# Multi-head attention, then tokens routed to eight feed-forward experts

A Trainium2 kernel in raw Bass, and a series of changes to it. Each change is traced through the code, then its result is given.

The kernel runs three phases in turn: layer-norm statistics with expert scores, attention interleaved with the choice of 1024 tokens per expert, and the expert networks with an indirect scatter of the result rows. Each phase queues steps per engine in a `Phase` object, and a plan runs them as a software pipeline in which stage 0 works one iteration ahead, the middle iterations being a hardware loop. Compute steps count on one semaphore per engine and group, and each DMA key has a semaphore of its own; `value` turns a step and an iteration into the count to wait for, and `prev` means the iteration before. In iterations where a stage does not run, `settle` pads the semaphores of its skipped steps, except for gpsimd DMAs and for DMA stages already finished. Most matrix products use high and low parts in three terms, accumulated in PSUM.

## The inputs

The reference program's inputs, by name, type and shape:

~~~text
L0_attn_x: float32 [16, 512, 256]
L0_attn_Wq: float32 [256, 256]
L0_attn_Wk: float32 [256, 256]
L0_attn_Wv: float32 [256, 256]
L0_attn_Wo: float32 [256, 256]
L0_attn_qn_w: float32 [16]
L0_attn_kn_w: float32 [16]
L0_ffn_centroids: float32 [8, 256]
L0_ffn_ln_g: float32 [256]
L0_ffn_ln_b: float32 [256]
L0_ffn_w1: float32 [8, 256, 1024]
L0_ffn_b1: float32 [8, 1024]
L0_ffn_w2: float32 [8, 1024, 256]
L0_ffn_b2: float32 [8, 256]
~~~

## The kernel

This version passes the check below. Parts that the changes do not touch are left out, as marked.

~~~python
import numpy as np
import concourse.bass as bass
from concourse import mybir
from contextlib import ExitStack
F32 = mybir.dt.float32
F32R = mybir.dt.float32r
BF16 = mybir.dt.bfloat16
I32 = mybir.dt.int32
U32 = mybir.dt.uint32
ALU = mybir.AluOpType
ACT = mybir.ActivationFunctionType
AX = mybir.AxisListType
B, N, D = 16, 512, 256
H, DH = 16, 16
E, F = 8, 1024
T = B * N
C = T // E
P = 128
NT = T // P
CH = N // P
KD = D // P
HU = P // DH
NFC = F // P
LN_EPS = 1e-5
RMS_EPS = float(np.finfo(np.float32).eps)
SCALE = DH ** -0.5
ROW_SHIFT, ROWS = 64, 96
SAFE_BOUND = 60.0
BITS = 2
STEPS = 32 // BITS
CAND = 2 ** BITS - 1
class Phase:
    def __init__(self, nc, name, ctx, last_stage):
        self.nc, self.name, self.ctx, self.last = nc, name, ctx, last_stage
        self.queue, self.where, self.sems, self.per = {}, {}, {}, {}
        self.first = {}
        self.apart = set()
    def sem(self, name):
        if name not in self.sems:
            self.sems[name] = self.ctx.enter_context(self.nc.semaphore(f"{self.name}_{name}"))
            self.per[name] = 0
        return name
    def op(self, eng, fn, after=(), key=None, stage=1, group=""):
        if key is not None:
            s = self.sem(f"{eng}{group}")
            self.per[s] += 1
            assert key not in self.where, key
            self.where[key] = (s, self.per[s])
        self.queue.setdefault(eng, []).append((fn, tuple(after), key, stage, group, 1))
    def dma(self, eng, fns, after=(), key=None, stage=1, group=""):
        s = self.sem("dma_" + "_".join(map(str, key)) if isinstance(key, tuple) else f"dma_{key}")
        self.per[s] += 16 * len(fns)
        self.where[key] = (s, self.per[s])
        if eng == "gpsimd":
            self.first[s] = stage - 1
        def issue(e, it):
            for f in fns:
                f(e, it).then_inc(self.sems[s], 16)
            return None
        self.queue.setdefault(eng, []).append((issue, tuple(after), key, stage, group, 16 * len(fns)))
    def value(self, step, it):
        s, k = self.where[step]
        return self.sems[s], (it - self.first.get(s, -1)) * self.per[s] + k
    def wait(self, e, after, it, apart):
        for a in after:
            back = 0
            if a[0] == "prev":
                back, a = 1, a[1]
            if back and isinstance(it, int) and self.value(a, it - back)[1] <= 0:
                continue
            e.wait_ge(*self.value(a, it - back))
            if apart and not isinstance(it, int):
                e.nop(nofuse=True)
    def body(self, eng, e, it, stages, groups):
        skipped = {}
        waited = {}
        def settle():
            for s, n in skipped.items():
                e.drain()
                e.sem_inc(self.sems[s], n)
            skipped.clear()
        for fn, after, key, stage, group, n in self.queue.get(eng, []):
            if stage not in stages or group not in groups:
                name = self.where[key][0] if key else ""
                over = not key or name in self.first or (name.startswith("dma_") and stage < min(stages))
                if not over and group in groups:
                    s = self.where[key][0]
                    skipped[s] = skipped.get(s, 0) + n
                continue
            settle()
            need = []
            for a in after:
                back, b = (1, a[1]) if a[0] == "prev" else (0, a)
                if b not in self.where:
                    raise KeyError(b)
                s, k = self.where[b]
                if waited.get(s, (-9, 0)) < (-back, k):
                    waited[s] = (-back, k)
                    need.append(a)
            self.wait(e, need, it, eng in ("gpsimd", "sync") or key in self.apart)
            ins = fn(e, it)
            if key is not None and ins is not None:
                ins.then_inc(self.sems[self.where[key][0]], 1)
        settle()
def run_phase(nc, phase, engines, plan):
    with nc.Block() as block:
        for eng in engines:
            def program(e, eng=eng):
                for its, stages, groups in plan:
                    if isinstance(its, int):
                        phase.body(eng, e, its, stages, groups)
                    elif any(x[3] in stages and x[4] in groups for x in phase.queue.get(eng, [])):
                        with e.Fori(its[0], its[1]) as it:
                            phase.body(eng, e, it, stages, groups)
            getattr(block, eng)(program)
def build(nc, a, out):
    x_rows = a["x"].rearrange("b n d -> (b n) d")
    x_batch = a["x"].rearrange("b (c p) d -> b p c d", p=P)
    attn_dram = nc.dram_tensor("attn_rows", (T, D), F32, kind="Internal").ap()
    order_dram = nc.dram_tensor("order", (T, 1), I32, kind="Internal").ap()
    parts_dram = nc.dram_tensor("parts", (2, 2, 2, P, N), F32, kind="Internal").ap()
    shift_dram = nc.dram_tensor("shifts", (2, HU * CH, P), F32, kind="Internal").ap()
    with ExitStack() as top:
        def sb(name, shape, dt, ctx=top):
            return ctx.enter_context(nc.sbuf_tensor(name, shape, dt))
        k = {}
        k["ident"] = sb("ident", [P, P], F32)
        k["gain"] = sb("gain", [P, KD], F32)
        k["offset"] = sb("offset", [P, KD], F32)
        k["eps_ln"] = sb("eps_ln", [P, CH], F32)
        k["half"] = sb("half", [P, CH], F32)
        k["mean"] = sb("mean", [P, NT], F32)
        k["rstd"] = sb("rstd", [P, NT], F32)
        k["tokens"] = sb("tokens", [P, NT], I32)
        k["slot_i"] = sb("slot_i", [P, NT], I32)
        with ExitStack() as mid:
            k["scores"] = sb("scores", [P, E, NT], F32, mid)
            statistics_and_scores(nc, a, x_batch, k)
            attention_and_routing(nc, a, x_batch, attn_dram, order_dram, parts_dram, shift_dram, k)
        experts(nc, a, x_rows, attn_dram, order_dram, out, k)
def layer_norm_steps(ph, tag, src, sem_src, stats, aggr, veps, rstd, k, dst, stage, free_dst=(), free_aggr=()):
    def stat(e, it):
        for c in range(CH):
            ins = e.bn_stats(stats[:, c, :], src[:, c, :])
        return ins
    ph.op("vector", stat, sem_src, (tag, "stat"), stage)
    def agg(e, it):
        for c in range(CH):
            ins = e.bn_aggr(aggr[:, c, :], stats[:, c, :])
        return ins
# ... lines 151 to 156 left out
    def scale(e, it):
        for c in range(CH):
            ins = e.tensor_scalar(dst[:, c, :], src[:, c, :], aggr[:, c, 0:1], rstd[:, c:c + 1],
                                  ALU.subtract, ALU.mult)
        return ins
    ph.op("vector", scale, [(tag, "rstd"), *free_dst], (tag, "out"), stage)
def statistics_and_scores(nc, a, x_batch, k):
    with ExitStack() as ctx:
        def sb(name, shape, dt):
            return ctx.enter_context(nc.sbuf_tensor(name, shape, dt))
# ... lines 167 to 174 left out
        turned = [[ctx.enter_context(nc.psum_tensor(f"s_t{r}{d}", [P, N], F32)) for d in range(KD)]
                  for r in range(2)]
        score = [ctx.enter_context(nc.psum_tensor(f"s_s{r}", [P, CH, E], F32)) for r in range(2)]
        s_const, s_pool = (ctx.enter_context(nc.semaphore(n)) for n in ("s_const", "s_pool"))
        with nc.Block() as block:
            @block.sync
            def _(e):
                loads = [(k["ident"][:, :], a["ident"]), (k["gain"][:, :], a["ln_g"]),
                         (k["offset"][:, :], a["ln_b"]), (k["tokens"][:, :], a["tokens"]),
                         (cent[:, :, :], a["centroids"])]
                for dst, src in loads:
                    e.dma_start(dst, src).then_inc(s_const, 16)
                e.wait_ge(s_const, 16 * len(loads))
            @block.gpsimd
            def _(e):
                e.memset(k["eps_ln"][:, :], LN_EPS)
                e.memset(k["half"][:, :], -0.5).then_inc(s_pool, 1)
                e.wait_ge(s_pool, 1)
        ph = Phase(nc, "s", ctx, 1)
        for r in range(2):
            def b(it, ahead=0, r=r):
                return 2 * (it + ahead) + r
# ... lines 197 to 203 left out
            def keep(e, it, rs=rs, mv=mv, b=b):
                e.tensor_copy(k["rstd"][:, bass.ds(CH * b(it), CH)], rs[:, :])
                return e.tensor_copy(k["mean"][:, bass.ds(CH * b(it), CH)], mv[:, :, 0])
# ... lines 207 to 210 left out
                def turn(e, it, r=r, d=d):
                    for c in range(CH):
                        ins = e.transpose(turned[r][d][:, c * P:(c + 1) * P],
                                          z[r][:, c, d * P:(d + 1) * P], k["ident"][:, :])
                    return ins
# ... lines 216 to 219 left out
            def score_mm(e, it, r=r):
                for c in range(CH):
                    for d in range(KD):
                        ins = e.matmul(score[r][:, c, :], normT[r][:, d, c * P:(c + 1) * P],
                                       cent[:, d, :], start=(d == 0), stop=(d == KD - 1))
                return ins
# ... lines 226 to 230 left out
        run_phase(nc, ph, ["sync", "vector", "gpsimd", "tensor", "scalar"],
                  [(-1, {0}, {""}), ((0, n - 1), {0, 1}, {""}), (n - 1, {1}, {""})])
def split_weights(nc, ctx, block, jobs, raw, sem_load, sem_hi, sem_lo):
    @block.sync
    def _(e):
        for (src, _, _), land in zip(jobs, raw):
            e.dma_start(land[:, :, :], src).then_inc(sem_load, 16)
        e.wait_ge(sem_load, 16 * len(jobs))
    @block.scalar
    def _(e):
        e.preload_act_table_set("natural_log_exp_and_others")
        e.wait_ge(sem_load, 16 * len(jobs))
        for (_, hi, _), land in zip(jobs, raw):
            e.activation(hi[:, :, :], land[:, :, :], ACT.Copy).then_inc(sem_hi, 1)
    @block.vector
    def _(e):
        for i, ((_, hi, lo), land) in enumerate(zip(jobs, raw)):
            e.wait_ge(sem_hi, i + 1)
            e.tensor_tensor(lo[:, :, :], land[:, :, :], hi[:, :, :].bitcast(F32), ALU.subtract).then_inc(sem_lo, 1)
def attention_and_routing(nc, a, x_batch, attn_dram, order_dram, parts_dram, shift_dram, k):
    G = 4
    VW = 32
    with ExitStack() as ctx:
        def sb(name, shape, dt):
            return ctx.enter_context(nc.sbuf_tensor(name, shape, dt))
        def ps(name, shape):
            return ctx.enter_context(nc.psum_tensor(name, shape, F32))
# ... lines 258 to 300 left out
        eq = sb("eq", [P, NT], BF16)
        need = sb("need", [P, 1], F32)
        cols = sb("cols", [P, NT], F32)
        zero = sb("zero", [P, NT], F32)
        csum = sb("csum", [P, NT], F32)
        rank = sb("rank", [P, NT], F32)
        tie = sb("tie", [P, NT], F32)
        sel = sb("sel", [P, NT], BF16)
        sel_i = sb("sel_i", [P, NT], I32)
        rank2 = sb("rank2", [P, NT], F32)
        slot = sb("slot", [P, NT], F32)
        base = sb("base", [P, 1], F32)
        lowest = sb("lowest", [P, 1], F32)
        S = [ps(f"S{i}", [P, 2, N]) for i in range(2)]
        pv = ps("pv", [P, N])
        W = [ps(f"W{i}", [P, N]) for i in range(2)]
        R = ps("R", [P, N])
        sems = [ctx.enter_context(nc.semaphore(n)) for n in ("a_ld", "a_hi", "a_lo", "a_c", "a_v", "a_t", "a_p", "a_f")]
        s_ld, s_hi, s_lo, s_c, s_v, s_t, s_p, s_f = sems
        with nc.Block() as block:
            jobs = [(a[f"w{n}"], w[n][0], w[n][1]) for n in "qkv"]
            split_weights(nc, ctx, block, jobs, [t[:, 0:KD, :] for t in (xb, xn, o_tok)], s_ld, s_hi, s_lo)
        with nc.Block() as block:
            @block.sync
            def _(e):
                loads = [(wo[:, :, :], a["wo"]), (headsum[:, :], a["headsum"]), (qk_w[:, :], a["qk_w"]),
                         (cand_bits[:, :, :], a["cand_bits"]), (steps_f[:, :], a["steps_f"])]
                for dst, src in loads:
                    e.dma_start(dst, src).then_inc(s_c, 16)
                e.wait_ge(s_c, 16 * len(loads))
            @block.vector
            def _(e):
                done = 0
                for t, val in ((eps_rms, RMS_EPS), (lowest, float(np.finfo(np.float32).min)), (base, 0.0), (slot, 0.0), (zero, 0.0), (ones_h, 1.0)):
                    e.memset(t[:, :], val)
                for u in range(2):
                    e.memset(v[u][:, :, :, :], 1.0)
                    for n in "qk":
                        e.memset(stack[n][u][:, :, :].bitcast(F32), 0.0).then_inc(s_v, 1)
                        done += 1
                e.wait_ge(s_v, done)
                for u in range(2):
                    e.memset(stack["k"][u][ROW_SHIFT:ROW_SHIFT + 2, :, :].bitcast(F32), 1.0)
                e.wait_ge(s_c, 16 * 5)
                e.scalar_tensor_tensor(wq_scale[:, :], qk_w[:, 0:1], SCALE, qk_w[:, 1:2], ALU.mult, ALU.mult).then_inc(s_v, 1)
                e.wait_ge(s_t, 1)
                e.tensor_reduce(flag_f[:, 0:1], R[0:1, 0:P], AX.X, ALU.max, apply_absolute_value=True).then_inc(s_v, 1)
                e.wait_ge(s_v, done + 2)
                e.tensor_scalar(flag[:, :], flag_f[:, 0:1], SAFE_BOUND / DH, None, ALU.is_gt).then_inc(s_v, 1)
            @block.gpsimd
            def _(e):
                e.memset(below[:, :], 1.0).then_inc(s_p, 1)
                e.wait_ge(s_p, 1)
                e.affine_select(out=below[:, :], in_=below[:, :], compare_op=ALU.is_ge, fill=0.0,
                                base=-1, pattern=[[1, P]], channel_multiplier=-1).then_inc(s_p, 1)
            @block.tensor
            def _(e):
                e.wait_ge(s_v, 5)
                e.transpose(R[0:1, 0:P], wq_scale[:, :], k["ident"][:, :]).then_inc(s_t, 1)
        ph = Phase(nc, "a", ctx, 2)
        job_release = []
        def job(fill, after, key, release, stage=1):
            j = len(job_release)
            free = ("prev", job_release_tail[j % 2]) if j < 2 else job_release[j - 2]
            job_release.append(release)
            bank = W[j % 2]
            ph.op("tensor", lambda e, it: fill(e, it, bank), [*after, free], key, stage)
            return bank
        job_release_tail = [("onorm", 1), ("onorm", 2)]
        def batch(it, stage):
            return it + 1 - stage
        def load_x():
            ph.dma("sync", [lambda e, it: e.dma_start(xb[:, :, :], x_batch[batch(it, 0)])],
                   [("prev", ("xn",))], ("x",), 0)
        def norm_x():
            def fn(e, it):
                b = batch(it, 0)
                for c in range(CH):
                    ins = e.tensor_scalar(xn[:, c, :], xb[:, c, :], k["mean"][:, bass.ds(CH * b + c, 1)],
                                          k["rstd"][:, bass.ds(CH * b + c, 1)], ALU.subtract, ALU.mult)
                return ins
            ph.op("vector", fn, [("x",), ("prev", ("xturn", KD - 1))], ("xn",), 0)
        def turn_x(d):
            def fn(e, it, bank):
                for c in range(CH):
                    ins = e.transpose(bank[:, c * P:(c + 1) * P], xn[:, c, d * P:(d + 1) * P], k["ident"][:, :])
                return ins
            bank = job(fn, [("xn",)], ("xturn", d), ("xlo", d), 0)
            ph.op("scalar", lambda e, it: e.activation(xT[0][:, d, :], bank[:, :], ACT.Copy),
                  [("xturn", d), ("vproj", 1)], ("xhi", d), 0)
            ph.op("vector", lambda e, it: e.tensor_tensor(xT[1][:, d, :], bank[:, :], xT[0][:, d, :].bitcast(F32), ALU.subtract),
                  [("xhi", d)], ("xlo", d), 0)
        PRODUCTS = ((0, 0), (0, 1), (1, 0))
        def ready_x(u):
            return [("prev", ("xlo", KD - 1)) if u else ("xlo", KD - 1)]
        def project(n, u, stage):
            def fn(e, it, bank):
                for i, (d, (pw, px)) in enumerate((d, pr) for d in range(KD) for pr in PRODUCTS):
                    ins = e.matmul(bank[:, :], w[n][pw][:, d, u * P:(u + 1) * P], xT[px][:, d, :],
                                   start=(i == 0), stop=(i == KD * len(PRODUCTS) - 1))
                return ins
            bank = job(fn, ready_x(u), (n, "proj", u), (n, "raw", u), stage)
            ph.op("vector", lambda e, it: e.tensor_copy(raw[n][:, :], bank[:, :]), [(n, "proj", u)], (n, "raw", u), stage)
            ph.op("gpsimd", lambda e, it: e.tensor_tensor(sq[n][:, :], raw[n][:, :], raw[n][:, :], ALU.mult),
                  [(n, "raw", u)], (n, "sq", u), stage)
        def rms(n, u, stage):
            bank = job(lambda e, it, bank: e.matmul(bank[:, :], headsum[:, :], sq[n][:, :], start=True, stop=True),
                       [(n, "sq", u)], (n, "ms", u), (n, "ln", u), stage)
            ph.op("scalar", lambda e, it: e.activation(inv[n][:, :], bank[:, :], ACT.Ln, bias=eps_rms[:, 0:1], scale=1.0 / DH),
                  [(n, "ms", u)], (n, "ln", u), stage)
            ph.op("scalar", lambda e, it: e.activation(inv[n][:, :], inv[n][:, :], ACT.Exp, scale=-0.5),
                  [(n, "ln", u)], (n, "inv", u), stage)
        def parts(n, u, stage):
            weight = wq_scale[:, 0:1] if n == "q" else 1.0
            ph.op("vector", lambda e, it: e.scalar_tensor_tensor(full[n][:, :], raw[n][:, :], weight, inv[n][:, :], ALU.mult, ALU.mult),
                  [(n, "inv", u), ("prev", (n, "lo", 0)) if u else (n, "lo", 1)], (n, "full", u), stage)
            out_before = ("prev", (n, "out", 0)) if u else (n, "out", 1)
            ph.op("vector", lambda e, it: e.tensor_copy(part[n][0][:, :], full[n][:, :]),
                  [(n, "full", u), out_before], (n, "hi", u), stage)
            ph.op("gpsimd", lambda e, it: e.tensor_tensor(part[n][1][:, :], full[n][:, :], part[n][0][:, :].bitcast(F32), ALU.subtract),
                  [(n, "hi", u)], (n, "lo", u), stage)
            i = "qk".index(n)
            ph.dma("sync", [lambda e, it, p=p: e.dma_start(parts_dram[u, i, p], part[n][p][:, :].bitcast(F32)) for p in range(2)],
                   [(n, "lo", u), ("prev", (n, "stack", u))], (n, "out", u), stage)
            order = (0, 0, 1) if n == "q" else (0, 1, 0)
            src = parts_dram[u, i].rearrange("s (h d) n -> s d h n", d=DH)
            last = ("qk_done", u)
            free = ("prev", last) if u == 1 or stage else last
            ph.dma("sync", [lambda e, it, r=r, p=p: e.dma_start(stack[n][u][r * DH:(r + 1) * DH, :, :].bitcast(F32), src[p])
                            for r, p in enumerate(order)],
                   [(n, "out", u), free], (n, "stack", u), stage)
        def project_v(u, stage):
            def fn(e, it, bank):
                for c in range(CH):
                    for i, (d, (px, pw)) in enumerate((d, pr) for d in range(KD) for pr in PRODUCTS):
                        ins = e.matmul(bank[:, c * P:(c + 1) * P], xT[px][:, d, c * P:(c + 1) * P],
                                       w["v"][pw][:, d, u * P:(u + 1) * P],
                                       start=(i == 0), stop=(i == KD * len(PRODUCTS) - 1))
                return ins
            bank = job(fn, ready_x(u), ("vproj", u), ("v", u), stage)
            busy = ("prev", ("pv_done", u)) if u == 1 else ("pv_done", u)
            ph.op("vector", lambda e, it: e.tensor_copy(
                v[u][:, :, :, 0:DH], bank[:, :].rearrange("p (c h d) -> p c h d", c=CH, h=HU)),
                [("vproj", u), busy], ("v", u), stage)
        s_g = {n: ctx.enter_context(nc.semaphore(f"g_{n}")) for n in ("mm", "red", "neg", "tp", "sh", "dma")}
        needed = {}
        def shift(u):
            pairs = HU * CH // 2
            def n_of(it):
                return 2 * it + u
            def pe(e, it):
                for i in range(pairs):
# ... lines 453 to 455 left out
                    for c in range(2):
                        ins = e.matmul(S[i % 2][:, c, :], stack["q"][u][0:3 * DH, h, (c0 + c) * P:(c0 + c + 1) * P],
                                       stack["k"][u][0:3 * DH, h, :], start=True, stop=True)
                    ins.then_inc(s_g["mm"], 1)
                e.wait_ge(s_g["neg"], n_of(it) + 1)
# ... lines 461 to 463 left out
            def dve(e, it):
# ... lines 465 to 467 left out
                e.wait_ge(s_g["red"], pairs * n_of(it) + pairs)
                e.tensor_scalar(mx[:, :], mx[:, :], -1.0, None, ALU.mult).then_inc(s_g["neg"], 1)
                e.wait_ge(s_g["tp"], n_of(it) + 1)
                e.tensor_copy(shf[:, :], S[0][0:HU * CH, 0, 0:P]).then_inc(s_g["sh"], 1)
                e.wait_ge(s_g["sh"], 3 * n_of(it) + 1)
                e.tensor_copy(sh[0][:, :], shf[:, :]).then_inc(s_g["sh"], 1)
                e.wait_ge(s_g["sh"], 3 * n_of(it) + 2)
                e.tensor_tensor(sh[1][:, :], shf[:, :], sh[0][:, :].bitcast(F32), ALU.subtract).then_inc(s_g["sh"], 1)
            def sp(e, it):
                e.wait_ge(s_g["sh"], 3 * n_of(it) + 3)
                e.nop(nofuse=True)
                for i in range(2):
                    e.dma_start(shift_dram[i], sh[i][:, :].bitcast(F32)).then_inc(s_g["dma"], 16)
                e.wait_ge(s_g["dma"], 64 * n_of(it) + 32)
                e.nop(nofuse=True)
                for i in range(2):
                    r = ROW_SHIFT + i
                    e.dma_start(stack["q"][u][r:r + 1, :, :].bitcast(F32),
                                shift_dram[i].rearrange("(o h c) q -> o h (c q)", o=1, h=HU)).then_inc(s_g["dma"], 16)
                e.wait_ge(s_g["dma"], 64 * n_of(it) + 64)
                e.nop(nofuse=True)
            def only(eng, fn):
                def run(e, it):
                    with e.If(needed[eng] > 0):
                        fn(e, it)
                    return None
                return run
            before = [("q", "stack", u), ("k", "stack", u)]
            if u == 0:
                before = [("prev", x) for x in before]
            exp_before = ("exp", 3, G - 1) if u else ("prev", ("exp", 7, G - 1))
            ph.op("tensor", only("tensor", pe), [*before, exp_before])
            ph.op("vector", only("vector", dve))
            ph.op("sync", only("sync", sp))
        def heads(s, j):
            u, g, half = s // 4, s % 4 // 2, s % 2
# ... lines 504 to 509 left out
            def fn(e, it):
                for c in range(2):
                    key = 2 * half + c
                    ins = e.matmul(S[j % 2][:, c, :], stack["k"][u][:, h, key * P:(key + 1) * P],
                                   stack["q"][u][:, h, :], start=True, stop=True)
                return ins
# ... lines 516 to 523 left out
            def fn(e, it):
                for j in range(G):
                    ins = e.matmul(pv[VW * j:VW * (j + 1), :], v[u][:, 2 * half + c, G * g + j, :],
                                   prob[s % 2][:, j, c, :], start=(half == 0 and c == 0), stop=(half == 1 and c == 1))
                return ins
# ... lines 529 to 540 left out
            def fn(e, it, bank):
                for c in range(CH):
                    ins = e.transpose(bank[:, c * P:(c + 1) * P], oT[q % 2][:, c * P:(c + 1) * P], k["ident"][:, :])
                return ins
# ... lines 545 to 553 left out
        def turn_o(d):
            def fn(e, it, bank):
                for c in range(CH):
                    ins = e.transpose(bank[:, c * P:(c + 1) * P], o_tok[:, c, d * P:(d + 1) * P], k["ident"][:, :])
                return ins
            bank = job(fn, [("onorm", 3)], ("o2turn", d), ("o2", d), 2)
            ph.op("scalar", lambda e, it: e.activation(oT2[:, d, :], bank[:, :], ACT.Copy),
                  [("o2turn", d), ("prev", ("wo", 1))], ("o2", d), 2)
        def project_o(i):
            def fn(e, it, bank):
                for c in range(2):
                    for d in range(KD):
                        ins = e.matmul(bank[:, c * D:(c + 1) * D], oT2[:, d, (2 * i + c) * P:(2 * i + c + 1) * P],
                                       wo[:, d, :], start=(d == 0), stop=(d == KD - 1))
                return ins
# ... lines 569 to 571 left out
            if i == 1:
                ph.dma("sync", [lambda e, it: e.dma_start(
                    attn_dram.rearrange("(b c p) d -> b p c d", c=CH, p=P)[it - 1], ao[:, :, :])],
                    [("woe", 0), ("woe", 1)], ("attn",), 2)
        def route(fn, eng="vector", after=(), key=None):
            ph.op(eng, fn, after, key, 1, "route")
        def bits_step(i):
# ... lines 579 to 603 left out
            def fn(e, it):
                e.matmul(R[:, NT:2 * NT], below[:, :], src[:, :], start=True, stop=True)
                return e.matmul(R[:, 2 * NT:3 * NT], ones_h[:, :], src[:, :], start=True, stop=True)
# ... lines 607 to 612 left out
        def choose():
# ... lines 614 to 617 left out
            def flags(dst, op):
                return lambda e, it: e.tensor_tensor(dst[:, :], k["scores"][:, bass.ds(it, 1), :].rearrange("p o t -> p (o t)"),
                                                     thr[:, 0:1].bitcast(F32).broadcast_to([P, NT]), op)
            route(flags(gt, ALU.is_gt), after=[("c_th",)], key=("c_gt",))
            route(flags(eq, ALU.is_equal), key=("c_eq",))
            route(lambda e, it: e.tensor_reduce(gt_cnt[:, :], gt[:, :], AX.X, ALU.add), after=[("c_gt",)], key=("c_gc",))
            route(lambda e, it: e.matmul(R[:, 0:1], ones_h[:, :], gt_cnt[:, :], start=True, stop=True), "tensor", [("c_gc",)], ("c_gn",))
            route(lambda e, it: e.tensor_scalar(need[:, :], R[:, 0:1], -1.0, float(C), ALU.mult, ALU.add), after=[("c_gn",)], key=("c_need",))
            ranks(eq, [("c_eq",), ("c_need",)], "tie")
            route(lambda e, it: e.tensor_tensor(rank[:, :], R[:, NT:2 * NT], csum[:, :], ALU.add), after=[("tie", "before")], key=("c_rank",))
            route(lambda e, it: e.scalar_tensor_tensor(tie[:, :], rank[:, :], need[:, 0:1], eq[:, :], ALU.is_lt, ALU.mult),
                  after=[("c_rank",)], key=("c_tie",))
            route(lambda e, it: e.tensor_tensor(sel[:, :], gt[:, :], tie[:, :], ALU.add), after=[("c_tie",)], key=("c_sel",))
            route(lambda e, it: e.tensor_copy(sel_i[:, :], sel[:, :]), after=[("c_sel",)], key=("c_seli",))
        def place():
            ranks(sel, [("c_sel",)], "slot")
            route(lambda e, it: e.tensor_tensor(rank2[:, :], R[:, NT:2 * NT], csum[:, :], ALU.add), after=[("slot", "before")], key=("p_rank",))
            route(lambda e, it: e.scalar_tensor_tensor(rank2[:, :], rank2[:, :], base[:, 0:1], sel[:, :], ALU.add, ALU.mult),
                  after=[("p_rank",)], key=("p_slot",))
            route(lambda e, it: e.tensor_tensor(slot[:, :], slot[:, :], rank2[:, :], ALU.add), after=[("p_slot",)], key=("p_sum",))
            route(lambda e, it: e.tensor_scalar(base[:, :], base[:, :], float(C), None, ALU.add), key=("p_base",))
            ph.apart.add(("r_taken",))
            route(lambda e, it: e.copy_predicated(
                k["scores"][:, :, :], sel_i[:, :].unsqueeze(1).broadcast_to([P, E, NT]),
                lowest[:, :].unsqueeze(1).broadcast_to([P, E, NT])),
                after=[("p_base",)], key=("r_taken",))
        def unit_ops(u, stage, at):
            return {at: [lambda: project("q", u, stage)],
                    at + 1: [lambda: project("k", u, stage), ],
                    at + 2: [lambda: rms("q", u, stage), lambda: project_v(u, stage)],
                    at + 3: [lambda: parts("q", u, stage), lambda: rms("k", u, stage)],
                    at + 4: [lambda: parts("k", u, stage)]}
        extra = {i: [] for i in range(17)}
        extra[0].append(lambda: normalise(3, 2))
# ... lines 652 to 678 left out
        place()
        assert len(job_release) % 2 == 0 and job_release[-2:] == job_release_tail, job_release
        with nc.Block() as block:
            def program_for(eng):
                def program(e):
                    if eng in ("tensor", "vector", "sync"):
                        needed[eng] = e.value_load(flag[0:1, 0:1], min_val=0, max_val=1)
                    for its, stages, groups in plan:
                        if isinstance(its, int):
                            ph.body(eng, e, its, stages, groups)
                        else:
                            with e.Fori(its[0], its[1]) as it:
                                ph.body(eng, e, it, stages, groups)
                return program
            both, rest = {"", "route"}, {""}
            plan = [(-1, {0}, both), (0, {0, 1}, both), ((1, E), {0, 1, 2}, both),
                    ((E, B - 1), {0, 1, 2}, rest), (B - 1, {1, 2}, rest), (B, {2}, rest)]
            for eng in ("sync", "scalar", "vector", "gpsimd", "tensor"):
                getattr(block, eng)(program_for(eng))
        s_o = [ctx.enter_context(nc.semaphore(f"o_{i}")) for i in range(2)]
        with nc.Block() as block:
            @block.vector
            def _(e):
                e.tensor_copy(k["slot_i"][:, :], slot[:, :]).then_inc(s_o[0], 1)
            @block.gpsimd
            def _(e):
                e.wait_ge(s_o[0], 1)
                for t in range(NT):
                    e.indirect_dma_start(out=order_dram, out_offset=bass.IndirectOffsetOnAxis(ap=k["slot_i"][:, t:t + 1], axis=0),
                                         in_=k["tokens"][:, t:t + 1], in_offset=None).then_inc(s_o[1], 16)
                e.wait_ge(s_o[1], 16 * NT)
def experts(nc, a, x_rows, attn_dram, order_dram, out, k):
    U = 2
    assert C == U * N
    with ExitStack() as ctx:
        def sb(name, shape, dt=F32):
            return ctx.enter_context(nc.sbuf_tensor(name, shape, dt))
# ... lines 716 to 736 left out
        up = [ctx.enter_context(nc.psum_tensor(f"up{i}", [P, N], F32)) for i in range(2)]
        turned = [ctx.enter_context(nc.psum_tensor(f"tu{i}", [P, N], F32)) for i in range(KD)]
        down = [ctx.enter_context(nc.psum_tensor(f"dn{c}", [P, N], F32)) for c in range(CH)]
        PRODUCTS = ((0, 0), (0, 1), (1, 0))
        s_c = ctx.enter_context(nc.semaphore("e_c"))
        with nc.Block() as block:
            @block.sync
            def _(e):
                loads = [(b1[:, :, :], a["b1"]), (b2[:, :, :].rearrange("p e d -> p (e d)"),
                          a["b2"].rearrange("(o e) d -> o (e d)", o=1).broadcast_to([P, E * D])),
                         (order[:, :, :, :].rearrange("p e u c -> p (e u c)"), order_dram.rearrange("(t p) o -> p (t o)", p=P))]
                for dst, src in loads:
                    e.dma_start(dst, src, allow_slow_non_contiguous=True).then_inc(s_c, 16)
                e.wait_ge(s_c, 16 * len(loads))
        ph = Phase(nc, "e", ctx, 1)
        def ex(it, stage):
            return it + 1 - stage
        def load_weights(name, raw, src):
            ph.dma("sync", [lambda e, it: e.dma_start(raw[:, :, :], src[ex(it, 0)])], [("prev", (name, "lo"))], (name, "raw"), 0)
        def split(name, raw, parts, last_use):
            ph.op("scalar", lambda e, it: e.activation(parts[0][:, :, :], raw[:, :, :], ACT.Copy),
                  [(name, "raw"), last_use], (name, "hi"), 0)
            ph.op("vector", lambda e, it: e.tensor_tensor(parts[1][:, :, :], raw[:, :, :], parts[0][:, :, :].bitcast(F32), ALU.subtract),
                  [(name, "hi")], (name, "lo"), 0)
# ... lines 761 to 771 left out
            def other(*step):
                return ("prev", step) if u else step
# ... lines 774 to 781 left out
        def turn(u, stage):
            def other(*step):
                return ("prev", step) if u else step
            for d in range(KD):
                def fn(e, it, d=d):
                    for c in range(CH):
                        ins = e.transpose(turned[d][:, c * P:(c + 1) * P], z[:, c, d * P:(d + 1) * P], k["ident"][:, :])
                    return ins
                ph.op("tensor", fn, [(f"g{u}n", "out"), other("affine", 1 - u, d)], ("turn", u, d), stage)
                ph.op("vector", lambda e, it, d=d: e.tensor_scalar(nf[:, d, :], turned[d][:, :], k["gain"][:, d:d + 1],
                                                                  k["offset"][:, d:d + 1], ALU.mult, ALU.add),
                      [("turn", u, d), other("nlo", 1 - u, d)], ("affine", u, d), stage)
                ph.op("scalar", lambda e, it, d=d: e.activation(nT[u][0][:, d, :], nf[:, d, :], ACT.Copy),
                      [("affine", u, d), other("up", u, NFC - 1)], ("nhi", u, d), stage)
                ph.op("gpsimd", lambda e, it, d=d: e.tensor_tensor(nT[u][1][:, d, :], nf[:, d, :], nT[u][0][:, d, :].bitcast(F32), ALU.subtract),
                      [("nhi", u, d)], ("nlo", u, d), stage)
        def layer_up(u, fc):
            def before(name, back):
                i = (NFC * u + fc) - back
                step = (name, i // NFC % 2, i % NFC)
                return ("prev", step) if i < 0 else step
            def fn(e, it):
                for i, (d, (pw, px)) in enumerate((d, pr) for d in range(KD) for pr in PRODUCTS):
                    ins = e.matmul(up[fc % 2][:, :], w1[pw][:, d, fc * P:(fc + 1) * P], nT[u][px][:, d, :],
                                   start=(i == 0), stop=(i == KD * len(PRODUCTS) - 1))
                return ins
            ready = ("nlo", u, KD - 1) if u else ("prev", ("nlo", u, KD - 1))
            ph.op("tensor", fn, [("prev", ("w1", "lo")), ready, before("gelu", 2)], ("up", u, fc))
            ph.apart.add(("gelu", u, fc))
            ph.op("scalar", lambda e, it: e.activation(act[fc % 2][:, :], up[fc % 2][:, :], ACT.Gelu_apprx_tanh,
                                                       bias=b1[:, bass.ds(it, 1), fc:fc + 1].rearrange("p o c -> p (o c)")),
                  [("up", u, fc), before("hlo", 2)], ("gelu", u, fc))
            ph.op("scalar", lambda e, it: e.activation(hid[0][:, fc, :], act[fc % 2][:, :], ACT.Copy),
                  [("gelu", u, fc), before("down", NFC)], ("hhi", u, fc))
            ph.op("vector", lambda e, it: e.tensor_tensor(hid[1][:, fc, :], act[fc % 2][:, :], hid[0][:, fc, :].bitcast(F32), ALU.subtract),
                  [("hhi", u, fc)], ("hlo", u, fc))
        def layer_down(u, fc):
            for c in range(CH):
                def fn(e, it, c=c):
                    for i, (ph_, pw) in enumerate(PRODUCTS):
                        ins = e.matmul(down[c][:, 0:D], hid[ph_][:, fc, c * P:(c + 1) * P], w2[pw][:, fc, :],
                                       start=(fc == 0 and i == 0), stop=(fc == NFC - 1 and i == len(PRODUCTS) - 1))
                    return ins
                after = [("hlo", u, fc), ("prev", ("w2", "lo"))]
                if fc == 0:
                    after.append(("t", 0, c) if u else ("prev", ("t", 1, c)))
                key = ("down_c", u, c) if fc == NFC - 1 and c < CH - 1 else ("down", u, fc) if c == CH - 1 else None
                ph.op("tensor", fn, after, key)
        def finish(u):
            for c in range(CH):
                ph.op("vector", lambda e, it, c=c: e.tensor_tensor(
                    y[u][:, c, :], down[c][:, 0:D], b2[:, bass.ds(it, 1), :].rearrange("p o d -> p (o d)"), ALU.add),
                    [("down_c", u, c) if c < CH - 1 else ("down", u, NFC - 1), ("prev", ("scatter", u))], ("t", u, c))
                base_of = ("base", u) if u else ("prev", ("base", u))
                ph.op("vector", lambda e, it, c=c: e.tensor_tensor(y[u][:, c, :], y[u][:, c, :], base[u][:, c, :], ALU.add),
                      [("t", u, c), base_of], ("y", u, c))
            ph.dma("gpsimd", [lambda e, it, c=c: e.indirect_dma_start(
                out=out, out_offset=bass.IndirectOffsetOnAxis(ap=rows[u][:, c:c + 1], axis=0),
                in_=y[u][:, c, :], in_offset=None) for c in range(CH)],
                [("y", u, CH - 1), ("rows", u) if u else ("prev", ("rows", u))], ("scatter", u))
        load_weights("w1", w1raw, a["w1"])
        load_weights("w2", w2raw, a["w2"])
        gather(0)
        for u in range(U):
            stage = 1 if u == 0 else 0
            for fc in range(NFC):
                layer_up(u, fc)
                if fc == 0:
                    prepare(1 - u, stage)
                    if u == 0:
                        gather(1)
                if fc == NFC - 3:
                    turn(1 - u, stage)
            if u == 1:
                split("w1", w1raw, w1, ("up", 1, NFC - 1))
            for fc in range(NFC):
                layer_down(u, fc)
            finish(u)
        split("w2", w2raw, w2, ("down", 1, NFC - 1))
        run_phase(nc, ph, ["sync", "gpsimd", "vector", "scalar", "tensor"],
                  [(-1, {0}, {""}), (0, {0, 1}, {""}), ((1, E - 1), {0, 1}, {""}), (E - 1, {1}, {""})])
        with nc.Block() as block:
            @block.sync
            def _(e):
                for u in range(U):
                    e.wait_ge(*ph.value(("scatter", u), E - 1))
def kernel(**inputs):
    import concourse.bacc as bacc
    from concourse.bass_utils import run_bass_kernel_spmd
    def on_partitions(w):
        return w.reshape(-1, P, w.shape[-1]).transpose(1, 0, 2)
    i = {n: np.asarray(v) for n, v in inputs.items()}
    row, col = np.arange(P)[:, None], np.arange(P)[None, :]
    shifts = [32 - BITS * (s + 1) for s in range(STEPS)]
    cand = np.array([[(c + 1) << s for c in range(CAND)] for s in shifts], np.uint32).view(np.int32)
    arrays = {
        "x": i["L0_attn_x"],
        "wq": on_partitions(i["L0_attn_Wq"].T), "wk": on_partitions(i["L0_attn_Wk"].T),
        "wv": on_partitions(i["L0_attn_Wv"].T), "wo": on_partitions(i["L0_attn_Wo"].T),
        "qk_w": np.stack([np.tile(i["L0_attn_qn_w"], HU), np.tile(i["L0_attn_kn_w"], HU)], 1),
# ... lines 882 to 895 left out
    for name, v in arrays.items():
        v = np.ascontiguousarray(v)
        maps[f"in_{name}"] = v
        aps[name] = nc.dram_tensor(f"in_{name}", v.shape, mybir.dt.from_np(v.dtype), kind="ExternalInput").ap()
    out = nc.dram_tensor("out", (T, D), F32, kind="ExternalOutput").ap()
# ... lines 901 to 904 left out
~~~

## The check

Each version is built for the chip and then run in the instruction-level simulator with its race detector on. The run must end, and the outputs must be finite and agree with the reference within bounds. A version can fail by a data race (a PSUM bank conflict among them), a semaphore race, a deadlock, NaN or inf, wrong values, a read of memory that it has not written, or a refusal by the build. The simulator fills memory that was never written with NaN and refuses most reads of bytes that still belong to an earlier tile.

## Change 1, to the kernel above

~~~diff
--- before.py
+++ after.py
@@ -33,7 +33,6 @@
     def __init__(self, nc, name, ctx, last_stage):
         self.nc, self.name, self.ctx, self.last = nc, name, ctx, last_stage
         self.queue, self.where, self.sems, self.per = {}, {}, {}, {}
-        self.first = {}
         self.apart = set()
     def sem(self, name):
         if name not in self.sems:
@@ -51,8 +50,6 @@
         s = self.sem("dma_" + "_".join(map(str, key)) if isinstance(key, tuple) else f"dma_{key}")
         self.per[s] += 16 * len(fns)
         self.where[key] = (s, self.per[s])
-        if eng == "gpsimd":
-            self.first[s] = stage - 1
         def issue(e, it):
             for f in fns:
                 f(e, it).then_inc(self.sems[s], 16)
@@ -60,13 +57,13 @@
         self.queue.setdefault(eng, []).append((issue, tuple(after), key, stage, group, 16 * len(fns)))
     def value(self, step, it):
         s, k = self.where[step]
-        return self.sems[s], (it - self.first.get(s, -1)) * self.per[s] + k
+        return self.sems[s], (it + 1) * self.per[s] + k
     def wait(self, e, after, it, apart):
         for a in after:
             back = 0
             if a[0] == "prev":
                 back, a = 1, a[1]
-            if back and isinstance(it, int) and self.value(a, it - back)[1] <= 0:
+            if back and isinstance(it, int) and it < 0:
                 continue
             e.wait_ge(*self.value(a, it - back))
             if apart and not isinstance(it, int):
@@ -81,9 +78,7 @@
             skipped.clear()
         for fn, after, key, stage, group, n in self.queue.get(eng, []):
             if stage not in stages or group not in groups:
-                name = self.where[key][0] if key else ""
-                over = not key or name in self.first or (name.startswith("dma_") and stage < min(stages))
-                if not over and group in groups:
+                if key is not None and group in groups:
                     s = self.where[key][0]
                     skipped[s] = skipped.get(s, 0) + n
                 continue
@@ -310,7 +305,7 @@
         rank2 = sb("rank2", [P, NT], F32)
         slot = sb("slot", [P, NT], F32)
         base = sb("base", [P, 1], F32)
-        lowest = sb("lowest", [P, 1], F32)
+        minus_inf = sb("minus_inf", [P, 1], F32)
         S = [ps(f"S{i}", [P, 2, N]) for i in range(2)]
         pv = ps("pv", [P, N])
         W = [ps(f"W{i}", [P, N]) for i in range(2)]
@@ -331,7 +326,7 @@
             @block.vector
             def _(e):
                 done = 0
-                for t, val in ((eps_rms, RMS_EPS), (lowest, float(np.finfo(np.float32).min)), (base, 0.0), (slot, 0.0), (zero, 0.0), (ones_h, 1.0)):
+                for t, val in ((eps_rms, RMS_EPS), (minus_inf, float("-inf")), (base, 0.0), (slot, 0.0), (zero, 0.0), (ones_h, 1.0)):
                     e.memset(t[:, :], val)
                 for u in range(2):
                     e.memset(v[u][:, :, :, :], 1.0)
@@ -413,8 +408,8 @@
         def parts(n, u, stage):
             weight = wq_scale[:, 0:1] if n == "q" else 1.0
             ph.op("vector", lambda e, it: e.scalar_tensor_tensor(full[n][:, :], raw[n][:, :], weight, inv[n][:, :], ALU.mult, ALU.mult),
-                  [(n, "inv", u), ("prev", (n, "lo", 0)) if u else (n, "lo", 1)], (n, "full", u), stage)
-            out_before = ("prev", (n, "out", 0)) if u else (n, "out", 1)
+                  [(n, "inv", u), (n, "lo", 0) if u else ("prev", (n, "lo", 1))], (n, "full", u), stage)
+            out_before = (n, "out", 0) if u == 1 else ("prev", (n, "out", 1))
             ph.op("vector", lambda e, it: e.tensor_copy(part[n][0][:, :], full[n][:, :]),
                   [(n, "full", u), out_before], (n, "hi", u), stage)
             ph.op("gpsimd", lambda e, it: e.tensor_tensor(part[n][1][:, :], full[n][:, :], part[n][0][:, :].bitcast(F32), ALU.subtract),
@@ -639,7 +634,7 @@
             ph.apart.add(("r_taken",))
             route(lambda e, it: e.copy_predicated(
                 k["scores"][:, :, :], sel_i[:, :].unsqueeze(1).broadcast_to([P, E, NT]),
-                lowest[:, :].unsqueeze(1).broadcast_to([P, E, NT])),
+                minus_inf[:, :].unsqueeze(1).broadcast_to([P, E, NT])),
                 after=[("p_base",)], key=("r_taken",))
         def unit_ops(u, stage, at):
             return {at: [lambda: project("q", u, stage)],
@@ -859,7 +854,7 @@
             finish(u)
         split("w2", w2raw, w2, ("down", 1, NFC - 1))
         run_phase(nc, ph, ["sync", "gpsimd", "vector", "scalar", "tensor"],
-                  [(-1, {0}, {""}), (0, {0, 1}, {""}), ((1, E - 1), {0, 1}, {""}), (E - 1, {1}, {""})])
+                  [(-1, {0}, {""}), ((0, E - 1), {0, 1}, {""}), (E - 1, {1}, {""})])
         with nc.Block() as block:
             @block.sync
             def _(e):
~~~

The change drops `first`, counts all semaphores from iteration -1, pads every skipped keyed step whose group is in the plan entry's groups, swaps same-iteration and `prev` waits in `parts`, fills taken scores with -inf, and loops expert iteration 0. Two things are to be checked: whether each `lo` and `out` wait in `parts` names a step issued earlier, and whether no `sem_inc` in `settle` lets a DMA wait pass before its data lands.

In the kernel above, the vector step `(n, "full", 0)` waits for `(n, "lo", 1)` of its own iteration, which follows `(n, "full", 1)` on vector, so unit 1 is queued first. Now `full` of unit 1 waits for `(n, "lo", 0)` of that same iteration. That gpsimd step waits for `(n, "hi", 0)`, which sits on vector behind the parked `full`: a closed circle. It lies in attention, as does the -inf operand of `copy_predicated`; `build` runs `statistics_and_scores` first.

There `b` covers two batches per iteration, so B = 16 gives n = 8, and stage 0 runs at iterations -1 to 6: eight x loads per `r`, 16 counts each if one transfer makes a load, as in `load_x`. The wait for the eighth then needs 128. At `(n - 1, {1}, {""})` sync skips the load, `if key is not None and group in groups:` counts it, and `settle` adds 16. Seven landed loads give 112, and the pad makes 128 while the eighth is in flight. `e.drain()` empties SP, not the DMA engines. Vector can therefore read x before it lands, on a chip too.

Verdict: it fails with a semaphore race.

Result: the version failed with a semaphore race.

~~~text
SemaphoreRace: DVE (I-263) waits for semaphore $104 s_dma_x_0 >= 128, which can be met by SP (I-102) (incremented it to 128) and also by SP (I-116) (incremented it to 144): on hardware the wait may pass after either.
~~~

## Change 2, to the kernel above

~~~diff
--- before.py
+++ after.py
@@ -33,7 +33,6 @@
     def __init__(self, nc, name, ctx, last_stage):
         self.nc, self.name, self.ctx, self.last = nc, name, ctx, last_stage
         self.queue, self.where, self.sems, self.per = {}, {}, {}, {}
-        self.first = {}
         self.apart = set()
     def sem(self, name):
         if name not in self.sems:
@@ -51,8 +50,6 @@
         s = self.sem("dma_" + "_".join(map(str, key)) if isinstance(key, tuple) else f"dma_{key}")
         self.per[s] += 16 * len(fns)
         self.where[key] = (s, self.per[s])
-        if eng == "gpsimd":
-            self.first[s] = stage - 1
         def issue(e, it):
             for f in fns:
                 f(e, it).then_inc(self.sems[s], 16)
@@ -60,13 +57,13 @@
         self.queue.setdefault(eng, []).append((issue, tuple(after), key, stage, group, 16 * len(fns)))
     def value(self, step, it):
         s, k = self.where[step]
-        return self.sems[s], (it - self.first.get(s, -1)) * self.per[s] + k
+        return self.sems[s], (it + 1) * self.per[s] + k
     def wait(self, e, after, it, apart):
         for a in after:
             back = 0
             if a[0] == "prev":
                 back, a = 1, a[1]
-            if back and isinstance(it, int) and self.value(a, it - back)[1] <= 0:
+            if back and isinstance(it, int) and it < 0:
                 continue
             e.wait_ge(*self.value(a, it - back))
             if apart and not isinstance(it, int):
@@ -81,8 +78,7 @@
             skipped.clear()
         for fn, after, key, stage, group, n in self.queue.get(eng, []):
             if stage not in stages or group not in groups:
-                name = self.where[key][0] if key else ""
-                over = not key or name in self.first or (name.startswith("dma_") and stage < min(stages))
+                over = self.where[key][0].startswith("dma_") and stage < min(stages) if key else True
                 if not over and group in groups:
                     s = self.where[key][0]
                     skipped[s] = skipped.get(s, 0) + n
@@ -310,7 +306,7 @@
         rank2 = sb("rank2", [P, NT], F32)
         slot = sb("slot", [P, NT], F32)
         base = sb("base", [P, 1], F32)
-        lowest = sb("lowest", [P, 1], F32)
+        minus_inf = sb("minus_inf", [P, 1], F32)
         S = [ps(f"S{i}", [P, 2, N]) for i in range(2)]
         pv = ps("pv", [P, N])
         W = [ps(f"W{i}", [P, N]) for i in range(2)]
@@ -331,7 +327,7 @@
             @block.vector
             def _(e):
                 done = 0
-                for t, val in ((eps_rms, RMS_EPS), (lowest, float(np.finfo(np.float32).min)), (base, 0.0), (slot, 0.0), (zero, 0.0), (ones_h, 1.0)):
+                for t, val in ((eps_rms, RMS_EPS), (minus_inf, float("-inf")), (base, 0.0), (slot, 0.0), (zero, 0.0), (ones_h, 1.0)):
                     e.memset(t[:, :], val)
                 for u in range(2):
                     e.memset(v[u][:, :, :, :], 1.0)
@@ -639,7 +635,7 @@
             ph.apart.add(("r_taken",))
             route(lambda e, it: e.copy_predicated(
                 k["scores"][:, :, :], sel_i[:, :].unsqueeze(1).broadcast_to([P, E, NT]),
-                lowest[:, :].unsqueeze(1).broadcast_to([P, E, NT])),
+                minus_inf[:, :].unsqueeze(1).broadcast_to([P, E, NT])),
                 after=[("p_base",)], key=("r_taken",))
         def unit_ops(u, stage, at):
             return {at: [lambda: project("q", u, stage)],
@@ -859,7 +855,7 @@
             finish(u)
         split("w2", w2raw, w2, ("down", 1, NFC - 1))
         run_phase(nc, ph, ["sync", "gpsimd", "vector", "scalar", "tensor"],
-                  [(-1, {0}, {""}), (0, {0, 1}, {""}), ((1, E - 1), {0, 1}, {""}), (E - 1, {1}, {""})])
+                  [(-1, {0}, {""}), ((0, E - 1), {0, 1}, {""}), (E - 1, {1}, {""})])
         with nc.Block() as block:
             @block.sync
             def _(e):
~~~

The change drops `first`, counts every semaphore from iteration -1, pads skipped gpsimd DMA steps too, fills taken scores with -inf, and folds expert iteration 0 into the loop. Two things are to be checked: whether the gpsimd DMA semaphores, such as that of `scatter`, are in a legal state when their first transfer is issued, and whether `choose` never selects a token whose `scores` entry is -inf.

`scatter` is a stage-1 gpsimd DMA of CH = 4 transfers, 64 counts per iteration. At the plan entry `(-1, {0}, {""})` the test `stage < min(stages)` is 1 < 0, so `over` is False and `settle` adds 64 before any transfer. The Trainium skill's page "DMA: Bandwidth & Descriptors" requires a DMA semaphore to be 0 at its first DMA use. This is a fault, but `build` calls `experts` after attention.

`minus_inf` is filled by the attention set-up with `float("-inf")`. Route steps are stage 1 and first run at `(0, {0, 1}, both)`. There `r_taken` gives `copy_predicated` the data operand `minus_inf[:, :].unsqueeze(1).broadcast_to([P, E, NT])`, 128·8·64 elements, every one of them -inf, and writes it into all eight score rows of each taken token. The check fails a version by NaN or inf, so this operand ends it at the first expert's choice, before any scatter. In `flags` the choice is not harmed: -inf is neither above nor equal to a finite `thr`. What is broken here is the rule of finite data.

Verdict: it produces NaN or inf.

Result: the version produced NaN or inf.

~~~text
NonfiniteError: minus_inf has 65536 nonfinite elements, 100%
~~~

## Change 3, to the kernel above

~~~diff
--- before.py
+++ after.py
@@ -66,11 +66,9 @@
             back = 0
             if a[0] == "prev":
                 back, a = 1, a[1]
-            if back and isinstance(it, int) and self.value(a, it - back)[1] <= 0:
+            if back and isinstance(it, int) and it < 0:
                 continue
             e.wait_ge(*self.value(a, it - back))
-            if apart and not isinstance(it, int):
-                e.nop(nofuse=True)
     def body(self, eng, e, it, stages, groups):
         skipped = {}
         waited = {}
~~~

The change removes the `nop` after loop-valued waits on gpsimd, sync and `apart` steps, and makes `wait` skip `prev` waits at build time only for iterations below 0. Two things are to be checked: whether the DMA, `copy_predicated` or `activation` after a loop-valued wait can be encoded with it, and whether the `prev` `scatter` wait at iteration 0 has a legal count already met.

A `nop` increments no semaphore and touches no buffer, and `e.wait_ge(*self.value(a, it - back))` stays on the same engine in front of the same step. For DMAs, the Trainium skill's page "DMA: Bandwidth & Descriptors" says a semaphore wait happens on the issuing sequencer before dispatch, so the transfer carries no wait. `copy_predicated` has fixed operands and one wait, on `("p_base",)`. `gelu` has two loop-valued waits and one loop-indexed operand, `b1`. The `t` step of `finish` at c = 0 already has that form without a `nop`: waits on `down_c` and `prev` `scatter`, and `b2[:, bass.ds(it, 1), :]`. Most gpsimd compute steps, such as `sq`, have fixed operands and loop-valued waits, a form that vector steps already have without a `nop`; `keep` and `rows_in` have a loop-indexed operand beside a loop-valued wait, as `t` does. Each step can be encoded.

For the skip rule, k is at most `per`. At iteration -1 a `prev` count is k - per, or k - 2·per for `scatter`; neither is positive, so the old test skipped them all as well. At iteration 0 an ordinary count is k, emitted under both tests. For `scatter`, `first` is 0 and k = per = 64, so the count is -64 + 64 = 0. That new wait is met at once, rightly, since no scatter precedes iteration 0.

Verdict: it passes the check.

Result: the version passed the check.

## Change 4, on top of change 3

~~~diff
--- before.py
+++ after.py
@@ -33,7 +33,6 @@
     def __init__(self, nc, name, ctx, last_stage):
         self.nc, self.name, self.ctx, self.last = nc, name, ctx, last_stage
         self.queue, self.where, self.sems, self.per = {}, {}, {}, {}
-        self.first = {}
         self.apart = set()
     def sem(self, name):
         if name not in self.sems:
@@ -51,8 +50,6 @@
         s = self.sem("dma_" + "_".join(map(str, key)) if isinstance(key, tuple) else f"dma_{key}")
         self.per[s] += 16 * len(fns)
         self.where[key] = (s, self.per[s])
-        if eng == "gpsimd":
-            self.first[s] = stage - 1
         def issue(e, it):
             for f in fns:
                 f(e, it).then_inc(self.sems[s], 16)
@@ -60,8 +57,8 @@
         self.queue.setdefault(eng, []).append((issue, tuple(after), key, stage, group, 16 * len(fns)))
     def value(self, step, it):
         s, k = self.where[step]
-        return self.sems[s], (it - self.first.get(s, -1)) * self.per[s] + k
-    def wait(self, e, after, it, apart):
+        return self.sems[s], (it + 1) * self.per[s] + k
+    def wait(self, e, after, it):
         for a in after:
             back = 0
             if a[0] == "prev":
@@ -79,9 +76,7 @@
             skipped.clear()
         for fn, after, key, stage, group, n in self.queue.get(eng, []):
             if stage not in stages or group not in groups:
-                name = self.where[key][0] if key else ""
-                over = not key or name in self.first or (name.startswith("dma_") and stage < min(stages))
-                if not over and group in groups:
+                if key is not None and group in groups:
                     s = self.where[key][0]
                     skipped[s] = skipped.get(s, 0) + n
                 continue
@@ -95,7 +90,9 @@
                 if waited.get(s, (-9, 0)) < (-back, k):
                     waited[s] = (-back, k)
                     need.append(a)
-            self.wait(e, need, it, eng in ("gpsimd", "sync") or key in self.apart)
+            self.wait(e, need, it)
+            if need and (eng in ("gpsimd", "sync") or key in self.apart) and not isinstance(it, int):
+                e.nop(nofuse=True)
             ins = fn(e, it)
             if key is not None and ins is not None:
                 ins.then_inc(self.sems[self.where[key][0]], 1)
@@ -308,7 +305,7 @@
         rank2 = sb("rank2", [P, NT], F32)
         slot = sb("slot", [P, NT], F32)
         base = sb("base", [P, 1], F32)
-        lowest = sb("lowest", [P, 1], F32)
+        minus_inf = sb("minus_inf", [P, 1], F32)
         S = [ps(f"S{i}", [P, 2, N]) for i in range(2)]
         pv = ps("pv", [P, N])
         W = [ps(f"W{i}", [P, N]) for i in range(2)]
@@ -329,7 +326,7 @@
             @block.vector
             def _(e):
                 done = 0
-                for t, val in ((eps_rms, RMS_EPS), (lowest, float(np.finfo(np.float32).min)), (base, 0.0), (slot, 0.0), (zero, 0.0), (ones_h, 1.0)):
+                for t, val in ((eps_rms, RMS_EPS), (minus_inf, float("-inf")), (base, 0.0), (slot, 0.0), (zero, 0.0), (ones_h, 1.0)):
                     e.memset(t[:, :], val)
                 for u in range(2):
                     e.memset(v[u][:, :, :, :], 1.0)
@@ -411,8 +408,8 @@
         def parts(n, u, stage):
             weight = wq_scale[:, 0:1] if n == "q" else 1.0
             ph.op("vector", lambda e, it: e.scalar_tensor_tensor(full[n][:, :], raw[n][:, :], weight, inv[n][:, :], ALU.mult, ALU.mult),
-                  [(n, "inv", u), ("prev", (n, "lo", 0)) if u else (n, "lo", 1)], (n, "full", u), stage)
-            out_before = ("prev", (n, "out", 0)) if u else (n, "out", 1)
+                  [(n, "inv", u), (n, "lo", 0) if u else ("prev", (n, "lo", 1))], (n, "full", u), stage)
+            out_before = (n, "out", 0) if u == 1 else ("prev", (n, "out", 1))
             ph.op("vector", lambda e, it: e.tensor_copy(part[n][0][:, :], full[n][:, :]),
                   [(n, "full", u), out_before], (n, "hi", u), stage)
             ph.op("gpsimd", lambda e, it: e.tensor_tensor(part[n][1][:, :], full[n][:, :], part[n][0][:, :].bitcast(F32), ALU.subtract),
@@ -637,7 +634,7 @@
             ph.apart.add(("r_taken",))
             route(lambda e, it: e.copy_predicated(
                 k["scores"][:, :, :], sel_i[:, :].unsqueeze(1).broadcast_to([P, E, NT]),
-                lowest[:, :].unsqueeze(1).broadcast_to([P, E, NT])),
+                minus_inf[:, :].unsqueeze(1).broadcast_to([P, E, NT])),
                 after=[("p_base",)], key=("r_taken",))
         def unit_ops(u, stage, at):
             return {at: [lambda: project("q", u, stage)],
@@ -857,7 +854,7 @@
             finish(u)
         split("w2", w2raw, w2, ("down", 1, NFC - 1))
         run_phase(nc, ph, ["sync", "gpsimd", "vector", "scalar", "tensor"],
-                  [(-1, {0}, {""}), (0, {0, 1}, {""}), ((1, E - 1), {0, 1}, {""}), (E - 1, {1}, {""})])
+                  [(-1, {0}, {""}), ((0, E - 1), {0, 1}, {""}), (E - 1, {1}, {""})])
         with nc.Block() as block:
             @block.sync
             def _(e):
~~~

The change drops `first`, pads every skipped keyed step whose group is in the plan entry's groups, issues one `nop` after a step's waits, swaps same-iteration and `prev` waits in `parts`, uses -inf for taken scores, and loops expert iteration 0. Two things are to be checked: whether padding by `settle` keeps each DMA semaphore behind its unlanded data, and whether each `lo` and `out` wait in `parts` can be met before its step runs.

In the statistics phase `b` covers two batches per iteration, so B = 16 gives n = 8, and stage 0 runs at iterations -1 to 6. That is eight x loads per `r`, 16 counts each if one transfer makes a load, as in `load_x`, and the wait for the eighth then needs 128. In the last entry, `(n - 1, {1}, {""})`, sync skips the stage-0 load; `if key is not None and group in groups:` counts it, and `settle` adds 16. Seven landed loads make 112, and the pad makes 128 with the eighth still moving. `e.drain()` empties SP, while the bytes are moved by DMA engines. Vector's wait passes and x may be read too early, on a chip as well.

In `parts` the version it starts from lets `(n, "full", 0)` wait for the same iteration's `(n, "lo", 1)`, so unit 1 is queued first on vector. Now `full` of unit 1 waits for `(n, "lo", 0)`, which waits for `(n, "hi", 0)`, queued behind that `full`: a deadlock. It and the -inf operand of `copy_predicated` lie in attention, which `build` runs after statistics, so the race is met first.

Verdict: it fails with a semaphore race.

Result: the version failed with a semaphore race.

~~~text
SemaphoreRace: DVE (I-262) waits for semaphore $104 s_dma_x_0 >= 128, which can be met by SP (I-102) (incremented it to 128) and also by SP (I-116) (incremented it to 144): on hardware the wait may pass after either.
~~~

## Change 5, to the kernel above

~~~diff
--- before.py
+++ after.py
@@ -807,7 +807,6 @@
                 return ins
             ready = ("nlo", u, KD - 1) if u else ("prev", ("nlo", u, KD - 1))
             ph.op("tensor", fn, [("prev", ("w1", "lo")), ready, before("gelu", 2)], ("up", u, fc))
-            ph.apart.add(("gelu", u, fc))
             ph.op("scalar", lambda e, it: e.activation(act[fc % 2][:, :], up[fc % 2][:, :], ACT.Gelu_apprx_tanh,
                                                        bias=b1[:, bass.ds(it, 1), fc:fc + 1].rearrange("p o c -> p (o c)")),
                   [("up", u, fc), before("hlo", 2)], ("gelu", u, fc))
@@ -859,7 +858,7 @@
             finish(u)
         split("w2", w2raw, w2, ("down", 1, NFC - 1))
         run_phase(nc, ph, ["sync", "gpsimd", "vector", "scalar", "tensor"],
-                  [(-1, {0}, {""}), (0, {0, 1}, {""}), ((1, E - 1), {0, 1}, {""}), (E - 1, {1}, {""})])
+                  [(-1, {0}, {""}), ((0, E - 1), {0, 1}, {""}), (E - 1, {1}, {""})])
         with nc.Block() as block:
             @block.sync
             def _(e):
~~~

The change takes the `gelu` steps out of `apart`, so no `nop` follows their waits, and folds iteration 0 of the expert plan into the loop. Two things are to be checked: whether the `gelu` activation can be encoded with a loop-valued wait beside its loop-indexed `b1` bias, and whether the `prev` waits on gpsimd DMA semaphores such as that of `scatter` have valid counts at iteration 0.

`gelu` waits for `("up", u, fc)` on the tensor semaphore and for `before("hlo", 2)` on the vector semaphore, and its one loop-indexed operand is `b1[:, bass.ds(it, 1), fc:fc + 1]`. In the same loop, the `t` step of `finish` at c = 0 waits for `down_c` and `prev` `scatter`, both loop-valued, reads `b2[:, bass.ds(it, 1), :]`, and is not in `apart`. On scalar, `hhi` follows its loop-valued wait on `gelu` without a `nop`. A `nop` adds no count, so both waits still stand in front of the activation, which can be encoded.

In the loop no `prev` wait is skipped. `scatter` has `first` = 0 and k = per = 64, so its count is (it - 1)·64 + 64 = 64·it. At iteration 0 that is 0, met with nothing issued yet; at iteration 7 it is 448, the seven earlier scatters. A stage-0 gpsimd DMA has `first` = -1, so at iteration 0 its count is k, reached by the transfer issued at -1. Ordinary semaphores ask for k, run or padded at -1. The closing wait is 7·64 + 64 = 512, eight scatters.

Verdict: it passes the check.

Result: the version passed the check.

## Change 6, to the kernel above

~~~diff
--- before.py
+++ after.py
@@ -475,17 +475,14 @@
                 e.tensor_tensor(sh[1][:, :], shf[:, :], sh[0][:, :].bitcast(F32), ALU.subtract).then_inc(s_g["sh"], 1)
             def sp(e, it):
                 e.wait_ge(s_g["sh"], 3 * n_of(it) + 3)
-                e.nop(nofuse=True)
                 for i in range(2):
                     e.dma_start(shift_dram[i], sh[i][:, :].bitcast(F32)).then_inc(s_g["dma"], 16)
                 e.wait_ge(s_g["dma"], 64 * n_of(it) + 32)
-                e.nop(nofuse=True)
                 for i in range(2):
                     r = ROW_SHIFT + i
                     e.dma_start(stack["q"][u][r:r + 1, :, :].bitcast(F32),
                                 shift_dram[i].rearrange("(o h c) q -> o h (c q)", o=1, h=HU)).then_inc(s_g["dma"], 16)
                 e.wait_ge(s_g["dma"], 64 * n_of(it) + 64)
-                e.nop(nofuse=True)
             def only(eng, fn):
                 def run(e, it):
                     with e.If(needed[eng] > 0):
~~~

The change removes the three `nop` instructions that followed the semaphore waits in `sp`, the sync part of `shift`. Two things are to be checked: whether each `dma_start` in `sp` can be encoded with the loop-valued wait on `s_g["sh"]` or `s_g["dma"]` before it, and whether the last wait on `s_g["dma"]` still takes effect with no instruction after it inside the `If`.

Both pairs of `dma_start` in `sp` use fixed addresses: `shift_dram[i]`, `sh[i]` and rows `r` of `stack["q"][u]`. Only the wait values contain `it`, through `n_of(it)`. The Trainium skill's page "DMA: Bandwidth & Descriptors" says a semaphore wait happens on the issuing sequencer before dispatch, so the transfers need not hold that value. With n for `n_of(it)`, `dve` adds 3 to `s_g["sh"]` per call and the first wait asks for 3n + 3. The first two transfers bring `s_g["dma"]` from 64n to 64n + 32, awaited before `shift_dram` is read back, and the next two bring it to 64n + 64. A `nop` adds to none of these counts.

The last `e.wait_ge(s_g["dma"], 64 * n_of(it) + 64)` is an entry of SP's own program. The set-up blocks end the same way: `e.wait_ge(s_c, 16 * len(loads))` has nothing after it, and later blocks rely on those loads. Here SP goes on only at 64n + 64, when all four transfers have landed, and so before its next call overwrites `shift_dram`. A `nop` after the wait ordered nothing further.

Verdict: it passes the check.

Result: the version passed the check.

## Change 7, on top of change 3

~~~diff
--- before.py
+++ after.py
@@ -79,9 +79,7 @@
             skipped.clear()
         for fn, after, key, stage, group, n in self.queue.get(eng, []):
             if stage not in stages or group not in groups:
-                name = self.where[key][0] if key else ""
-                over = not key or name in self.first or (name.startswith("dma_") and stage < min(stages))
-                if not over and group in groups:
+                if key is not None and group in groups:
                     s = self.where[key][0]
                     skipped[s] = skipped.get(s, 0) + n
                 continue
~~~

The change makes `body` count every skipped keyed step whose group is in the plan entry's groups for padding by `settle`, including gpsimd DMA steps and DMA steps of a stage already finished. Two things are to be checked: whether the counts that `value` derives from `first` match the padded semaphores of steps such as `scatter`, and whether a `sem_inc` in the last plan entry cannot satisfy a wait on a DMA still in flight.

`scatter` is a stage-1 gpsimd DMA with `first` = 0 and 64 counts per iteration, so `prev` `scatter` in `finish` asks for 64·it. The entry `(-1, {0}, {""})` skips it, and `settle` now adds 64. The semaphore then holds 64 more than the landed scatters, so `t` can overwrite `y[u]` while the previous scatter still reads it. This is a real fault, but it lies in `experts`, the last phase that `build` calls.

The statistics phase comes first. Its `b` covers two batches per iteration, so B = 16 gives n = 8, and stage 0 runs at iterations -1 to 6: eight x loads per `r`, 16 counts each if one transfer makes a load, as in `load_x`. The wait for the eighth then asks for 128. At `(n - 1, {1}, {""})` sync skips the load, `if key is not None and group in groups:` counts it, and the last `settle` issues `e.sem_inc(self.sems[s], n)` with 16. Seven landed loads make 112, and the pad makes 128 while the eighth is moving. `e.drain()` empties SP, not the DMA engines, so vector's wait can pass before x has landed, on a chip too.

Verdict: it fails with a semaphore race.

Result: the version failed with a semaphore race.

~~~text
SemaphoreRace: DVE (I-256) waits for semaphore $104 s_dma_x_0 >= 128, which can be met by SP (I-101) (incremented it to 128) and also by SP (I-114) (incremented it to 144): on hardware the wait may pass after either.
~~~
